# Cross-attention followed by a top-2 routed mixture-of-experts layer

A Trainium2 kernel in raw Bass, and a series of changes to it. Each change is traced through the code, then its result is given.

The attention part runs as a software pipeline over pairs of batches: `slots` unrolls the first and last slots and loops over the rest, and each engine carries out its share of several chunks per slot. The query, key and expert weights and the activations that they multiply are split into F32R halves; the split query and key projections go through `comp` into `dense`, three parts per row, and SP copies each head's rows from `dense` into `blk`, which is zero elsewhere, so that one matmul gives the scores of four heads. `by_query` scores feed the row maximum, whose negative is sent back into two rows of `blk`, and `by_key` scores feed the exponential. A later phase, driven by `tiles`, runs the experts over routed rows, and a last loop adds the two expert results to the residual. Semaphores counted per chunk and parity order the engines and the DMA transfers.

## The inputs

The reference program's inputs, by name, type and shape:

~~~text
x: float32 [64, 128, 128]
ctx_1024: float32 [64, 120, 128]
mask_BxS2_bf0: bool [64, 120]
L0_xattn_Wq: float32 [128, 128]
L0_xattn_bq: float32 [128]
L0_xattn_Wk: float32 [128, 128]
L0_xattn_bk: float32 [128]
L0_xattn_Wv: float32 [128, 128]
L0_xattn_bv: float32 [128]
L0_xattn_Wo: float32 [128, 128]
L0_xattn_bo: float32 [128]
L0_ffn_Wr: float32 [8, 128]
L0_ffn_W1: float32 [8, 128, 512]
L0_ffn_b1: float32 [8, 512]
L0_ffn_W2: float32 [8, 512, 128]
L0_ffn_b2: float32 [8, 128]
~~~

## The kernel

This version passes the check below. Parts that the changes do not touch are left out, as marked.

~~~python
from contextlib import ExitStack
import concourse.bass as bass
from concourse import mybir
F32 = mybir.dt.float32
F32R = mybir.dt.float32r
U32 = mybir.dt.uint32
I32 = mybir.dt.int32
BF16 = mybir.dt.bfloat16
ALU = mybir.AluOpType
ACT = mybir.ActivationFunctionType
AX = mybir.AxisListType
P = 128
MASKED = -float(2**100)
EPS = 1e-5
class At:
    def __init__(self, pair, parity):
        self.pair, self.parity = pair, parity
    def __add__(self, k):
        n = self.parity + k
        return At(self.pair + n // 2 if n // 2 else self.pair, n % 2)
    def count(self, each, more=0):
        return self.pair * (2 * each) + (self.parity * each + more)
    def uses(self, each, more=0):
        return self.pair * each + (each + more)
def moe_attention(nc, x, ctx, mask, Wq, bq, Wk, bk, Wv, bv, Wo, bo, Wr, W1, b1, W2, b2, out):
    B, S, D = x.shape
    KL = ctx.shape[1]
    E, _, HID = W1.shape
    H, DH = 16, 8
    G, J = 4, 4
    R = 32
    MSK, MHI, MLO = 31, 3, 7
    KIND = 4
    UNITS, PROJ = 9, 5
    NCH = B // 2
    HC = HID // P
    TB = 512
    NTOK = B * S
    TN = TB // P
    NT = (2 * NTOK + E * (TB - 1)) // TB
    REGION = NTOK + TB
    SPARE = E * REGION
    ROW = D + 4
    NOWHERE = 1 << 20
    NQ = B // TN
    SCALE = float(DH) ** -0.5
    N2 = 2 * S
    K2 = 2 * KL
    KW = 256
    with ExitStack() as st:
        sb = lambda name, shape, dt=F32: st.enter_context(nc.sbuf_tensor(name, shape, dt))
        sem = lambda name: st.enter_context(nc.semaphore(name))
        two = lambda name: [sem(f"{name}{k}") for k in range(2)]
        xres = sb("xres", [P, B, D])
        x2s = sb("x2s", [P, N2])
        ctxin = [sb(f"ctxin{k}", [KL, 2, D]) for k in range(2)]
        xn = [sb(f"xn{k}", [P, 2, D]) for k in range(2)]
# ... lines 58 to 60 left out
        xcTl = [sb(f"xcTl{k}", [P, N2 + KW], F32R) for k in range(2)]
        comp = sb("comp", [P, 4, KW], F32R)
        dense = [sb(f"dense{k}", [P, G, 2, KW], F32R) for k in range(2)]
        blk = [sb(f"blk{k}", [P, G, J, 2, KW], F32R) for k in range(2)]
        vs_all = [sb(f"vs{k}", [P, 2, H, R]) for k in range(2)]
        vs = [v[0:KL] for v in vs_all]
        NP = 4
        pt_all = [sb(f"pt{k}", [P, J, S]) for k in range(NP)]
        pt = [p[0:KL] for p in pt_all]
        mx = sb("mx", [P, 2, G, J])
        negm = [sb(f"negm{k}", [J * G * 2, 2, S], F32R) for k in range(2)]
        ots = [sb(f"ots{k}", [P, G, S]) for k in range(2)]
        rden = sb("rden", [P, G, J])
        on = sb("on", [P, H, DH])
        onT = sb("onT", [P, S])
        wq2 = [sb(f"wq{k}", [P, D], F32R) for k in ("hi", "lo")]
        wk2 = [sb(f"wk{k}", [P, D], F32R) for k in ("hi", "lo")]
        wraw = sb("wraw", [P, 4, D])
        brow = sb("brow", [2, 2, D])
        augw = sb("augw", [2, D], F32R)
        aug = [sb(f"aug{k}", [P, D], F32R) for k in "qk"]
        ones2 = sb("ones2", [P, N2], F32R)
        masku = sb("masku", [B, KL], mask.dtype)
        maskf = sb("maskf", [B, KL], F32R)
        rowsel = [sb(f"rowsel{k}", [P, 1]) for k in "qk"]
        bvb = sb("bvb", [P, D])
        bvT = sb("bvT", [P, P])
        bob = sb("bob", [P, D])
        ident = sb("ident", [P, P])
        wrT = sb("wrT", [P, E])
        wrraw = sb("wrraw", [E, D])
        stats = sb("stats", [P, 4, 6])
        mv = sb("mv", [P, 4, 2])
        ve = sb("ve", [P, 4])
        nve = sb("nve", [P, 4])
        vbits = sb("vbits", [P, 4], I32)
        ys = [sb(f"y{k}", [P, 4]) for k in range(2)]
        yy = sb("yy", [P, 4])
        vyy = sb("vyy", [P, 4])
        top = sb("top", [P, 2, 8])
        topd = sb("topd", [P, 2, 8])
        tope = sb("tope", [P, 2, 8])
        tsum = sb("tsum", [P, 2])
        tinv = sb("tinv", [P, 2])
        tidx = sb("tidx", [P, 2, 8], U32)
        pick = sb("pick", [P, 4])
        hot = sb("hot", [P, 2, 2, E], BF16)
        taken = sb("taken", [P, 2, E], BF16)
        taken2 = sb("taken2", [P, E], BF16)
# ... lines 110 to 153 left out
        NY = 4
        wflat = flat(wsp, "p k w n").bitcast(F32).rearrange("p (k b d) -> p k b d", k=NY, b=TN)
        yin = [pt_all, [wflat[:, k] for k in range(NY)]]
        bank = [st.enter_context(nc.psum_tensor(f"bank{k}", [P, 512], F32)) for k in range(8)]
# ... lines 158 to 192 left out
        xd = nc.dram_tensor("xd", (SPARE + TB, ROW), F32, kind="Internal").ap()
        yd = nc.dram_tensor("yd", (2 * NTOK, D), F32, kind="Internal").ap()
        wd = nc.dram_tensor("wd", (E, P, 4 * HID), F32R, kind="Internal").ap()
        maskd = nc.dram_tensor("maskd", (B, KL), F32R, kind="Internal").ap()
        out_done = sem("out_done")
        def slots(eng, body):
            for s in range(-2, 4):
                body(At(s // 2, s % 2), s)
            with eng.Fori(2, NCH // 2 - 2) as pair:
                body(At(pair, 0), None)
                body(At(pair, 1), None)
            for s in range(NCH - 4, NCH + 2):
                body(At(s // 2, s % 2), s)
        def tiles(eng, body):
            for t in range(-1, 4):
                body(At(t // 2, t % 2), t)
            with eng.Fori(2, NT // 2 - 1) as pair:
                body(At(pair, 0), None)
                body(At(pair, 1), None)
            for t in range(2 * (NT // 2 - 1), NT + 1):
                body(At(t // 2, t % 2), t)
        WSLOTS = {n: e for e, n in enumerate((0, 1, *range(NCH - 4, NCH + 2)))}
        def alone(eng, semaphore, value):
            if not isinstance(value, int):
                value = eng.to_reg(value)
                eng.wait_ge(ident_done, 2)
            eng.wait_ge(semaphore, value)
        def has(n, ahead):
            return n is None or 0 <= n + ahead < NT
        def third(n, ahead):
            return n is None or n + ahead >= 2
        def exists(s, back):
            return s is None or 0 <= s + back < NCH
        block = st.enter_context(nc.Block())
        @block.sync
        def _(sp):
            def load_x(c):
                sp.dma_start(xres[:, bass.ds(c.count(2), 2), :],
                             x[bass.ds(c.count(2), 2), :, :].rearrange("b s d -> s b d")).then_inc(x_in[c.parity], 16)
            load_x(At(0, 0))
            for k, w in enumerate((Wq, Wk, Wv, Wo)):
                sp.dma_start(wraw[:, k, :], w).then_inc(w_in, 16)
            for k, b in enumerate((bq, bk)):
                sp.dma_start(brow[:, k, :], b.rearrange("(a n) -> a n", a=1).to_broadcast([2, D])).then_inc(w_in, 16)
            sp.dma_start(wrraw[:, :], Wr).then_inc(w_in, 16)
            sp.dma_start(masku[:, :], mask).then_inc(mask_in, 16)
# ... lines 239 to 242 left out
            def load_ctx(c):
                sp.dma_start(ctxin[c.parity][:, :, :],
                             ctx[bass.ds(c.count(2), 2), :, :].rearrange("b s d -> s b d")).then_inc(ctx_in[c.parity], 16)
# ... lines 246 to 251 left out
            sp.wait_ge(zrow_done, 2)
            sp.dma_start(xd[SPARE:SPARE + TB, :].rearrange("(p n) w -> p n w", p=P), zrows[:, :, :]).then_inc(spare_done, 16)
            def slot(s, n):
                if n in WSLOTS:
                    e = WSLOTS[n]
                    if e >= 1:
                        sp.wait_ge(wsplit, 2 * e)
                    sp.dma_start(hid[:, 0, :], W1[e]).then_inc(wraw_in, 16)
                    sp.dma_start(hid[:, 1, :].rearrange("p (c n) -> p c n", c=HC),
                                 W2[e].rearrange("(c p) n -> p c n", p=P)).then_inc(wraw_in, 16)
                if exists(n, 4):
                    if exists(n, 2):
                        sp.wait_ge(lnx_done, s.count(1, 3))
                    load_x(s + 4)
                if exists(n, 3) and (n is None or n >= -1):
                    sp.wait_ge(tx_full, s.count(1, 2))
                    load_ctx(s + 3)
                if exists(n, 2):
                    c = s + 2
                    k = c.parity
                    if n is None or n >= 0:
                        sp.wait_ge(b_full, s.count(8, 8))
                    else:
                        sp.wait_ge(drow_set, 4)
                    sp.dma_start(dense[k][MSK:P:R, :, 1, 0:K2].bitcast(F32),
                                 maskd.bitcast(F32)[bass.ds(c.count(2), 2), :].rearrange("(a c b) k -> a c (b k)", a=1, c=1)
                                 .to_broadcast([J, G, K2])).then_inc(drow[k], 16)
                    sp.wait_ge(comp_lo, c.count(1, 1))
                    for part, src in enumerate((comp[:, 1:4:2, :], comp[:, 1:3, :], comp[:, 0:4:3, :])):
                        for g in range(G):
                            sp.dma_start(dense[k][part:P:KIND, g].bitcast(F32),
                                         src[R * g:R * g + R].bitcast(F32)).then_inc(drow[k], 16)
                    sp.wait_ge(drow[k], c.uses(16 * (1 + 3 * G)))
                    if n is not None and n < 0:
                        sp.wait_ge(pool_done, 2)
                    for j in range(J):
                        sp.dma_start(blk[k][R * j:R * j + R, :, j].bitcast(F32).rearrange("p g w n -> p g (w n)"),
                                     dense[k][R * j:R * j + R].bitcast(F32).rearrange("p g w n -> p g (w n)")).then_inc(blks[k], 16)
                if exists(n, 1):
                    c = s + 1
                    sp.wait_ge(nm_split, c.count(2, 2))
                    for half, row in enumerate((MHI, MLO)):
                        for b in range(2):
                            sp.dma_start(blk[c.parity][row:row + 1, :, :, 0, b * S:(b + 1) * S].bitcast(F32).rearrange("a g j q -> a (g j) q"),
                                         negm[c.parity][b * G * J:(b + 1) * G * J, half, :].bitcast(F32)).then_inc(mrow[c.parity], 16)
                if n in WSLOTS:
                    sp.wait_ge(wsplit, 2 * (WSLOTS[n] + 1))
                    sp.dma_start(wd[WSLOTS[n]].bitcast(F32), wsp[:].rearrange("p k w n -> p (k w n)").bitcast(F32)).then_inc(wsave, 16)
            slots(sp, slot)
            sp.wait_ge(tables, 1)
            for e in range(E):
                row = sp.value_load(tab_t[0:1, e:e + 1], min_val=0, max_val=SPARE - TB)
                sp.dma_start(xd[bass.ds(row, TB), :].rearrange("(p n) w -> p n w", p=P), zrows[:, :, :]).then_inc(tail_done, 16)
            for k in range(2):
                sp.wait_ge(scat[k], 64 * (NCH // 2))
            sp.wait_ge(wsave, 16 * E)
            sp.wait_ge(tail_done, 16 * E)
            sp.wait_ge(spare_done, 16)
            def expert(t):
                return sp.value_load(tab_e[0:1, bass.ds(t.count(1), 1)], min_val=0, max_val=E - 1)
            def step(t, n):
                ahead = range(0, 4) if n == -1 else (3,)
# ... lines 314 to 347 left out
            def load_y(k, q):
                for i in range(2):
                    sp.dma_start(yin[i][k][:, :, :],
                                 yd[bass.ds(q * TB + i * NTOK, TB), :].rearrange("(b t) d -> t b d", t=P)).then_inc(y_in[k], 16)
# ... lines 352 to 358 left out
        def _(pool):
            g = nc.gpsimd
            g.memset(ident[:, :], 0.0).then_inc(ident_done, 1)
            pool.wait_ge(ident_done, 1)
            g.affine_select(out=ident[:, :], in_=ident[:, :], compare_op=ALU.not_equal, fill=1.0, base=0,
                            pattern=[[-1, P]], channel_multiplier=1).then_inc(ident_done, 1)
            for k in range(2):
                g.memset(blk[k][:].bitcast(F32), 0.0).then_inc(pool_done, 1)
            for k in range(2):
                g.memset(vs[k][:], 0.0).then_inc(vs_zero, 1)
# ... lines 369 to 386 left out
            def slot(s, n):
# ... lines 388 to 396 left out
                if exists(n, 2):
                    k = c.parity
                    pool.wait_ge(tx_taken, c.count(1, 1))
                    if n is None or n >= 0:
                        alone(pool, w_full, s.count(UNITS, 1))
                    g.tensor_scalar(xcTh[k][:, :], xcT[k][:, :], 1.0, 0.0, ALU.mult, ALU.add).then_inc(hi_done, 1)
                    alone(pool, hi_done, c.count(1, 1))
                    g.tensor_tensor(xcTl[k][:, :], xcT[k][:, :], xcTh[k][:, :], ALU.subtract).then_inc(hl_done, 1)
                if n in WSLOTS:
                    e = WSLOTS[n]
                    pool.wait_ge(wraw_in, 32 * (e + 1))
                    if e >= 1:
                        pool.wait_ge(wsave, 16 * e)
                    g.tensor_scalar(wsp[:, 0], hid[:], 1.0, 0.0, ALU.mult, ALU.add).then_inc(wsplit, 1)
                    pool.wait_ge(wsplit, 2 * e + 1)
                    g.tensor_tensor(wsp[:, 1], hid[:], wsp[:, 0], ALU.subtract).then_inc(wsplit, 1)
                if exists(n, -1):
                    r = s + -1
                    alone(pool, ln2_done, r.count(1, 1))
                    rw = rows[r.parity]
                    g.tensor_scalar(rw[:, :, 1, 0:D], rw[:, :, 0, 0:D], 1.0, 0.0, ALU.mult, ALU.add).then_inc(rows2, 1)
                    g.tensor_scalar(rw[:, :, :, D:D + 1].bitcast(I32).rearrange("p b k a -> p (b k a)"), idf[:, :], 1.0, 0.0, ALU.mult, ALU.add).then_inc(rows2, 1)
                    alone(pool, rows2, r.count(3, 2))
                    g.tensor_scalar(idf[:, :], idf[:, :], 1.0, float(N2), ALU.mult, ALU.add).then_inc(rows2, 1)
                    alone(pool, rows2, r.count(3, 3))
                if exists(n, -2):
# ... lines 423 to 429 left out
            def keep_places(t, n, d):
                f = t + d
                alone(pool, x_tile[f.parity], f.uses(16))
                if third(n, d):
                    alone(pool, idn_done, f.count(1, -1))
                g.tensor_copy(sht[f.parity][:, :], xrow[f.parity][:, :, D + 1])
                g.tensor_copy(idt[f.parity][:, :], xrow[f.parity][:, :, D:D + 1].bitcast(I32).rearrange("p n a -> p (n a)")).then_inc(id_done, 1)
# ... lines 437 to 457 left out
        def _(dve):
            v = nc.vector
            chain = [0]
            def link(ins):
                chain[0] += 1
                ins.then_inc(dve_chain, 1)
                dve.wait_ge(dve_chain, chain[0])
            def put(ins):
                chain[0] += 1
                ins.then_inc(dve_chain, 1)
            def settle():
                dve.wait_ge(dve_chain, chain[0])
            def normalise(m, first):
# ... lines 471 to 473 left out
                if not first:
                    dve.wait_ge(on_done, s.count(2, k))
                v.reciprocal(rden[:].rearrange("p g j -> p (g j)"), src[:, :, DH]).then_inc(rc_done, 1)
                dve.wait_ge(rc_done, s.count(2, k + 1))
                if not first:
                    dve.wait_ge(ont_full, s.count(2, k))
                v.tensor_tensor(on[:], src[:, :, 0:DH],
                                rden[:].rearrange("p g (j a) -> p (g j) a", a=1).to_broadcast([P, H, DH]),
                                ALU.mult).then_inc(on_done, 1)
            def residual(m):
                s, k = m
                dve.wait_ge(wo_full, s.count(2, k + 1))
                dve.wait_ge(xbo_done, s.count(1, 0 if k < 0 else 1))
                xb = xres[:, bass.ds(s.count(2, k), 1), :].rearrange("p a d -> p (a d)")
                v.tensor_tensor(xb, small[1][:, 0:D], xb, ALU.add).then_inc(x1_done, 1)
            def slot(s, n):
                c = s + 1
                k = c.parity
                LN = 14
                def lower_qk():
                    if not exists(n, 2):
                        return
                    f = s + 2
                    dve.wait_ge(comp_hi, f.count(1, 1))
                    v.tensor_tensor(comp[:, 0:4:2, :], wide[PROJ % 3][:, :].rearrange("p (w n) -> p w n", w=2),
                                    comp[:, 1:4:2, :], ALU.subtract).then_inc(comp_lo, 1)
                def best(u):
                    b, gg = divmod(u, G)
                    i = u + (u >= PROJ)
                    dve.wait_ge(w_full, c.count(UNITS, u + 2 + (u >= PROJ and exists(n, 2))))
                    v.tensor_reduce(mx[:, b, gg, :], wide[i % 3][:, 0:J * KL].rearrange("p (j k) -> p j k", j=J),
                                    op=ALU.max, axis=AX.X).then_inc(w_free, 1)
                def newton(k):
                    if not todo:
# ... lines 508 to 523 left out
                def route(k):
# ... lines 525 to 529 left out
                    elif k == 1:
                        dve.wait_ge(top_exp, r.count(1, 1))
                        v.tensor_reduce(tsum[:, :], tope[:], op=ALU.add, axis=AX.X).then_inc(top_chain, 1)
                    elif k == 2:
                        dve.wait_ge(top_chain, r.count(6, 2))
# ... lines 535 to 542 left out
                    elif k == 4:
                        dve.wait_ge(top_chain, r.count(6, 4))
                        v.tensor_tensor(rows[r.parity][:, :, :, D + 1], tope[:, :, 0:2],
                                        tinv[:].rearrange("p (b a) -> p b a", a=1).to_broadcast([P, 2, 2]),
                                        ALU.mult).then_inc(routed, 1)
                        if exists(n, -3):
                            dve.wait_ge(pos_chain, r.count(3))
                        v.tensor_tensor(taken[:], hot[:, :, 0, :], hot[:, :, 1, :], ALU.add).then_inc(top_chain, 1)
                    else:
                        dve.wait_ge(top_chain, r.count(6, 5))
                        v.tensor_tensor(taken2[:, :], taken[:, 0, :], taken[:, 1, :], ALU.add).then_inc(top_chain, 1)
                def position(k):
                    if not exists(n, -2):
                        return
                    if k == 0:
                        dve.wait_ge(pos_full, r.count(1, 1))
                        v.tensor_tensor(place[:], small[1][:, 16:16 + 2 * E].rearrange("p (b e) -> p b e", b=2),
                                        region[:].rearrange("p (a e) -> p a e", a=1).to_broadcast([P, 2, E]), ALU.add).then_inc(pos_taken, 1)
                        v.tensor_tensor(before[:, :], before[:, :], taken2[:, :], ALU.add).then_inc(pos_chain, 1)
                    elif k == 1:
                        dve.wait_ge(pos_taken, r.count(1, 1))
# ... lines 564 to 567 left out
                    elif k == 2:
                        dve.wait_ge(pos_chain, r.count(3, 2))
                        v.tensor_reduce(posf[:, :], placed[:], op=ALU.add, axis=AX.X).then_inc(pos_chain, 1)
                    else:
                        dve.wait_ge(pos_chain, r.count(3, 3))
# ... lines 573 to 575 left out
                def norm_x():
                    if exists(n, 3):
                        f = s + 3
                        dve.wait_ge(ln_chain, (s + 3).count(LN, 14))
                        if exists(n, 1):
                            dve.wait_ge(tx_full, s.count(1, 2))
                        for b in range(2):
                            last = v.tensor_scalar(xn[f.parity][:, b:b + 1, :], xres[:, bass.ds(f.count(2, b), 1), :],
                                                   mv[:, b, 0:1], ys[1][:, b:b + 1], ALU.subtract, ALU.mult)
                        last.then_inc(lnx_done, 1)
                def norm_x1():
                    if exists(n, -1):
                        m = s + -1
                        dve.wait_ge(ln_chain, (s + 3).count(LN, 14))
                        if exists(n, -2):
                            dve.wait_ge(x2t_full, s.count(1, -1))
                        if exists(n, -3):
                            dve.wait_ge(scat[m.parity], m.uses(64, -64))
                        for b in range(2):
                            last = v.tensor_scalar(rows[m.parity][:, b:b + 1, 0, 0:D], xres[:, bass.ds(m.count(2, b), 1), :],
                                                   mv[:, 2 + b, 0:1], ys[1][:, 2 + b:3 + b], ALU.subtract, ALU.mult)
                        last.then_inc(ln2_done, 1)
# ... lines 598 to 628 left out
                if todo:
                    dve.wait_ge(ln_chain, (s + 3).count(LN, 2))
                    v.tensor_scalar(ve[:, :], mv[:, :, 1], EPS, None, ALU.add).then_inc(ln_chain, 1)
                newton(0)
                newton(1)
# ... lines 634 to 653 left out
                if exists(n, 1):
                    dve.wait_ge(nm_full, c.count(1, 1))
                    nsrc = small[0][0:J * G * 2, 0:S]
                    v.tensor_scalar(negm[k][:, 0, :], nsrc, -1.0, None, ALU.mult).then_inc(nm_split, 1)
                    dve.wait_ge(nm_split, c.count(2, 1))
                    v.scalar_tensor_tensor(negm[k][:, 1, :], nsrc, -1.0, negm[k][:, 0, :], ALU.mult, ALU.subtract).then_inc(nm_split, 1)
                if exists(n, -1):
                    alone(dve, rl_full, s.count(1))
# ... lines 662 to 665 left out
                        last = v.max(top[:, b, :], lg[:, b, :])
                    last.then_inc(top_max, 1)
                    alone(dve, top_max, s.count(1))
                    for b in range(2):
                        last = v.max_index(tidx[:, b, :], top[:, b, :], lg[:, b, :])
                    last.then_inc(rl_taken, 1)
                    v.tensor_tensor(topd[:], top[:], top[:, :, 0:1].to_broadcast([P, 2, E]), ALU.subtract).then_inc(top_sub, 1)
                position(2)
                norm_x()
                position(3)
            put(v.memset(mv[:], 1.0))
            for k in range(2):
                put(v.memset(xcT[k][:, N2 + K2:N2 + KW], 0.0))
            link(v.memset(stats[:], 1.0))
            dve.wait_ge(ident_done, 2)
            slot(At(-2, 1), -3)
            dve.wait_ge(mask_in, 16)
            v.tensor_copy(maskf[:, :], masku[:, :]).then_inc(mask_f, 1)
            put(v.memset(ones2[:].bitcast(F32), 0.0))
            for k in range(2):
                put(v.memset(aug[k][:].bitcast(F32), 0.0))
            settle()
            put(v.memset(ones2[0:2, :].bitcast(F32), 1.0))
            for k in range(2):
                put(v.memset(dense[k][:].bitcast(F32), 1.0))
            dve.wait_ge(ident_done, 2)
            put(v.tensor_reduce(rowsel[0][:, :], ident[:, MSK:P:R], op=ALU.add, axis=AX.X))
            put(v.tensor_reduce(rowsel[1][:, :], ident[:, KIND - 1:P:KIND], op=ALU.add, axis=AX.X))
            settle()
            for k in range(2):
                v.tensor_scalar(dense[k][:, :, 0], dense[k][:, :, 0].bitcast(F32), rowsel[0][:, 0:1], MASKED, ALU.mult, ALU.mult).then_inc(drow_set, 1)
                v.tensor_scalar(dense[k][:, :, 1], dense[k][:, :, 1].bitcast(F32), rowsel[1][:, 0:1], None, ALU.mult).then_inc(drow_set, 1)
            dve.wait_ge(w_in, 7 * 16)
            dve.wait_ge(bo_done, 1)
            v.tensor_copy(bvT[:, :], bank[3][:, 0:P]).then_inc(bo_done, 1)
            dve.wait_ge(w_in2, 32)
            dve.wait_ge(bo_done, 3)
            v.tensor_tensor(bob[:, :], bank[4][:, 0:D], bob[:, :], ALU.add).then_inc(bo_done, 1)
            settle()
            for k in range(2):
                link(v.tensor_scalar(augw[:, :], brow[:, k, :], ident[0:2, 1:2], None, ALU.mult))
                link(v.tensor_tensor(aug[k][0:2, :], brow[:, k, :], augw[:, :], ALU.subtract))
            for k, (raw, halves) in enumerate(((1, wk2), (0, wq2))):
                dve.wait_ge(wst_hi, k + 1)
                put(v.tensor_tensor(halves[1][:, :], wraw[:, raw, :], halves[0][:, :], ALU.subtract))
            dve.wait_ge(wr_T, 2)
            put(v.tensor_copy(bsb[:, :, 0:HC], small[0][:, E:E + E * HC].rearrange("p (e c) -> p e c", e=E)))
            put(v.tensor_copy(bsb[:, :, HC:HC + 1], small[0][:, E + E * HC:2 * E + E * HC].rearrange("p (e a) -> p e a", a=1)))
            v.tensor_copy(wrT[:, :], small[0][:, 0:E]).then_inc(prep, 1)
            dve.wait_ge(kept, 9)
            put(v.tensor_copy(tri[:, :], trif[:, :]))
            put(v.memset(ones[:, :], 1.0))
            link(v.memset(before[:, :], 0.0))
            slots(dve, slot)
            dve.wait_ge(cnt_full, 1)
            link(v.tensor_copy(cnt[:, :], small[0][0:1, 0:E]))
            link(v.tensor_tensor(over[:], cnt[:].rearrange("a (e j) -> a e j", j=1).to_broadcast([1, E, NTOK // TB]), thr[:], ALU.is_gt))
            link(v.tensor_reduce(cum[0][:, :], over[:], op=ALU.add, axis=AX.X))
            for k, step in enumerate((1, 2, 4)):
                old, new = cum[k], cum[k + 1]
                link(v.tensor_copy(new[:, 0:step], old[:, 0:step]))
                link(v.tensor_tensor(new[:, step:E], old[:, step:E], old[:, 0:E - step], ALU.add))
            link(v.tensor_tensor(past[:], tix[:], cum[3][:].rearrange("a (j e) -> a j e", j=1).to_broadcast([1, NT, E]), ALU.is_ge))
            link(v.tensor_reduce(tile_e[:, :], past[:], op=ALU.add, axis=AX.X))
            link(v.tensor_tensor(pastn[:], past[:], cum[0][:].rearrange("a (j e) -> a j e", j=1).to_broadcast([1, NT, E]), ALU.mult))
            link(v.tensor_reduce(tile_s[:, :], pastn[:], op=ALU.add, axis=AX.X))
            link(v.tensor_tensor(tile_r[0][:, :], tix[:, :, 0], tile_s[:, :], ALU.subtract))
            link(v.tensor_scalar(tile_r[1][:, :], tile_e[:, :], float(REGION), None, ALU.mult))
            link(v.scalar_tensor_tensor(tile_r[2][:, :], tile_r[0][:, :], float(TB), tile_r[1][:, :], ALU.mult, ALU.add))
            link(v.tensor_scalar(tab_r[:, :], tile_r[2][:, :], float(SPARE), None, ALU.min))
            link(v.tensor_scalar(tab_e[:, :], tile_e[:, :], float(E - 1), None, ALU.min))
            v.tensor_tensor(tab_t[:, :], cnt[:, :], region[0:1, :], ALU.add).then_inc(tables, 1)
            def lower(t, c):
                dve.wait_ge(h_val, t.count(HC, c + 1))
                v.tensor_tensor(hhl[:, 1, c, :], hid[:, c % 2, :], hhl[:, 0, c, :], ALU.subtract).then_inc(h_lo, 1)
            def lower_x(t):
                dve.wait_ge(xt_hi, t.count(1, 1))
                v.tensor_tensor(xTl[t.parity], bank[4][:, :], xTh[t.parity], ALU.subtract).then_inc(xt_lo, 1)
            def step(t, n):
                if n == -1:
                    lower_x(t + 1)
                for c in range(HC):
# ... lines 748 to 751 left out
                    if c == 2 and has(n, -1):
# ... lines 753 to 757 left out
                        v.tensor_tensor(yrow[p.parity][:], bank[6][:, :].rearrange("p (n d) -> p n d", n=TN),
                                        shn[p.parity][:].rearrange("p (n a) -> p n a", a=1).to_broadcast([P, TN, D]), ALU.mult).then_inc(yr_taken, 1)
                if has(n, 0):
                    dve.wait_ge(yt_full, t.count(1, 1))
                    if has(n, -1):
                        dve.wait_ge(yr_full, t.count(1))
                    v.tensor_scalar(yT[:, :], ysum[t.parity][:, :], b2tile[t.parity][:, 0:1], None, ALU.add).then_inc(yt_taken, 1)
            tiles(dve, step)
            def combine(k, it):
                q = it * NY + k
                dve.wait_ge(y_in[k], it * 32 + 32)
                for i, done in enumerate((fin_a, fin_b)):
                    if i:
                        dve.wait_ge(fin_a, q + 1)
                    xb = xres[:, bass.ds(q * TN, TN), :]
                    v.tensor_tensor(xb, yin[i][k][:, :, :], xb, ALU.add).then_inc(done, 1)
            with dve.Fori(0, NQ // NY) as it:
                for k in range(NY):
                    combine(k, it)
        @block.scalar
        def _(act):
            a = nc.scalar
            act.wait_ge(w_in, 7 * 16)
            for raw, halves in ((1, wk2), (0, wq2)):
                a.activation(halves[0][:, :], wraw[:, raw, :], ACT.Copy).then_inc(wst_hi, 1)
            def upper_qk(s, n):
                f = s + 2
                if n == -2:
                    act.wait_ge(w_full, 1)
                else:
                    act.wait_ge(w_full, (s + 1).count(UNITS, PROJ + 2))
                    act.wait_ge(drow[1 - f.parity], (s + 1).uses(16 * (1 + 3 * G)))
                a.activation(comp[:, 1:4:2, :], wide[PROJ % 3][:, :].rearrange("p (w n) -> p w n", w=2), ACT.Copy).then_inc(comp_hi, 1)
            def exponentials(s, t, n):
                if exists(n, 0):
                    act.wait_ge(b_full, s.count(8, t + 1))
                    if t >= NP or n != 0:
                        act.wait_ge(pv_done, s.count(8, t - NP + 1))
                    a.activation(pt[t % NP][:].rearrange("p j q -> p (j q)"), scores[t % 2][0:KL, :], ACT.Exp,
                                 scale=SCALE).then_inc(exp_done, 1)
            def slot(s, n):
                c = s + 1
                if exists(n, -1):
                    take_on(s, -1)
                for t in range(8):
                    if t < 7:
                        exponentials(s, t, n)
                    if t == 6:
                        exponentials(s, 7, n)
# ... lines 807 to 810 left out
                    if t == 2 and exists(n, 1):
# ... lines 812 to 816 left out
                        a.activation(vs[c.parity][:, :, :, 0:DH].rearrange("p b h d -> p (b h) d"),
                                     small[0][0:KL, 0:2 * D].rearrange("p (b h d) -> p (b h) d", b=2, h=H), ACT.Copy).then_inc(v_taken, 1)
                    if t == 2 and exists(n, 2):
                        f = s + 2
                        act.wait_ge(tx_full, f.count(1, 1))
                        if n is None or n >= 0:
                            act.wait_ge(hl_done, s.count(1, 1))
                            act.wait_ge(v_full, s.count(1, 1))
                        a.activation(xcT[f.parity][:, 0:N2 + K2], small[1][:, 0:N2 + K2], ACT.Copy).then_inc(tx_taken, 1)
                    if t == 6 and exists(n, 0):
                        take_on(s, 0)
                    if t == 6 and exists(n, -1):
                        act.wait_ge(x2t_full, s.count(1))
                        if n != 1:
                            act.wait_ge(rl_full, s.count(1, -1))
                        a.activation(x2s[:, :], small[0][:, 0:N2], ACT.Copy).then_inc(x2t_taken, 1)
                if exists(n, 0):
                    take_heads(s, 1, n)
# ... lines 835 to 837 left out
            def take_heads(s, b, n):
                act.wait_ge(pv_done, s.count(8, 4 * b + 4))
                if n != 0:
                    act.wait_ge(ott_full, s.count(2, b - 1))
                a.activation(ots[b][:].rearrange("p g q -> p (g q)"), heads[:, :], ACT.Copy).then_inc(ot_taken, 1)
            def take_on(s, k):
                act.wait_ge(ont_full, s.count(2, k + 1))
                if isinstance(s.pair, int) and s.count(2, k) == 0:
                    pass
                else:
                    act.wait_ge(wo_full, s.count(2, k))
                a.activation(onT[:, :], small[1][:, 0:S], ACT.Copy).then_inc(ont_taken, 1)
            slots(act, slot)
            def upper_x(t, n, d):
                f = t + d
                act.wait_ge(xt_full, f.count(1, 1))
                if third(n, d):
                    act.wait_ge(h_full, f.count(HC, -HC))
                a.activation(xTh[f.parity], bank[4][:, :], ACT.Copy).then_inc(xt_hi, 1)
            def step(t, n):
                if n == -1:
# ... lines 859 to 879 left out
        def _(pe):
            t_ = nc.tensor
            pe.wait_ge(ident_done, 2)
            pe.wait_ge(w_in, 7 * 16)
            pe.wait_ge(b_in, 32)
            t_.transpose(small[0][:, 0:E], wrraw[:, :], ident[0:E, 0:E]).then_inc(wr_T, 1)
            nb = E * (HC + 1)
            t_.transpose(small[0][:, E:E + nb], braw[:, :], ident[0:nb, 0:nb]).then_inc(wr_T, 1)
            pe.wait_ge(w_in2, 32)
            t_.transpose(bank[3][:, 0:P], bvb[:, :], ident[:, :]).then_inc(bo_done, 1)
            pe.wait_ge(bo_done, 2)
            t_.matmul(bank[4][:, 0:D], bvT[:, :], wraw[:, 3, :], start=True, stop=True).then_inc(bo_done, 1)
            def unit_free(s, i, n):
                if i >= 3:
                    if i - 3 != PROJ:
                        pe.wait_ge(w_free, (s + 1).count(2 * G, i - 2 - (i - 3 > PROJ)))
                    elif exists(n, 2):
                        pe.wait_ge(comp_lo, s.count(1, 3))
                    else:
                        pe.wait_ge(w_free, (s + 1).count(2 * G, i - 5))
                elif n != -1:
                    pe.wait_ge(w_free, s.count(2 * G, i + 6))
                elif i == PROJ % 3:
                    pe.wait_ge(comp_lo, 1)
# ... lines 904 to 918 left out
            def values(c, n):
                if n == 0:
                    pe.wait_ge(nm_split, 2)
                elif n != -1:
                    pe.wait_ge(on_done, (c + -1).count(2))
                for b in range(2):
                    last = t_.matmul(small[0][0:KL, b * D:(b + 1) * D],
                                     xcT[c.parity][:, N2 + b * KL:N2 + (b + 1) * KL], wraw[:, 2, :], start=True, stop=True)
                last.then_inc(v_full, 1)
            def turn_heads(s, k):
                pe.wait_ge(ot_taken, s.count(2, k + 1))
                for g in range(G):
                    last = t_.transpose(small[0][:, g * P:(g + 1) * P], ots[k % 2][:, g, :], ident[:, :])
                last.then_inc(ott_full, 1)
            def turn_on(s, k):
                pe.wait_ge(on_done, s.count(2, k + 1))
                t_.transpose(small[1][:, 0:S], on[:].rearrange("p h d -> p (h d)"), ident[:, :]).then_inc(ont_full, 1)
            def project_out(s, k):
                pe.wait_ge(ont_taken, s.count(2, k + 1))
                t_.matmul(small[1][:, 0:D], onT[:, :], wraw[:, 3, :], start=True, stop=True).then_inc(wo_full, 1)
            def by_query(s, u, n):
                c = s + 1
                b, g = divmod(u, G)
                i = u + (u >= PROJ)
                if u == 0:
                    pe.wait_ge(blks[c.parity], c.uses(64))
                unit_free(s, i, n)
                t_.matmul(wide[i % 3][:, 0:J * KL].rearrange("p (j k) -> p j k", j=J), dense[c.parity][:, g, 0, b * S:(b + 1) * S],
                          blk[c.parity][:, g, :, 1, b * KL:(b + 1) * KL], start=True, stop=True).then_inc(w_full, 1)
            def by_key(s, t, n):
                b, g = divmod(t, G)
                if t == 0:
                    pe.wait_ge(mrow[s.parity], s.uses(64))
                if n != 0 or t >= 2:
                    pe.wait_ge(exp_done, s.count(8, t - 1))
                t_.matmul(scores[t % 2][0:KL, :].rearrange("p (j q) -> p j q", j=J), dense[s.parity][:, g, 1, b * KL:(b + 1) * KL],
                          blk[s.parity][:, g, :, 0, b * S:(b + 1) * S], start=True, stop=True).then_inc(b_full, 1)
            def weigh(s, t, n):
                b, g = divmod(t, G)
                pe.wait_ge(exp_done, s.count(8, t + 1))
                if g == 0 and not (n == 0 and b == 0):
                    pe.wait_ge(ot_taken, s.count(2, b))
                for j in range(J):
                    last = t_.matmul(heads[R * j:R * j + R, g * S:(g + 1) * S], vs[s.parity][:, b, G * g + j, :],
                                     pt[t % NP][:, j, :], start=True, stop=True, tile_position=(0, R * j))
                last.then_inc(pv_done, 1)
# ... lines 965 to 1064 left out
            def turn_x(t, n, d):
                f = t + d
                pe.wait_ge(x_tile[f.parity], f.uses(16))
                if not (n == -1 and d == 1):
                    pe.wait_ge(xt_lo, f.count(1))
                for j in range(TN):
                    last = t_.transpose(bank[4][:, j * P:(j + 1) * P], xrow[f.parity][:, j, 0:D], ident[:, :])
                last.then_inc(xt_full, 1)
# ... lines 1073 to 1115 left out
_INS = ['x', 'ctx_1024', 'mask_BxS2_bf0', 'L0_xattn_Wq', 'L0_xattn_bq', 'L0_xattn_Wk', 'L0_xattn_bk', 'L0_xattn_Wv',
        'L0_xattn_bv', 'L0_xattn_Wo', 'L0_xattn_bo', 'L0_ffn_Wr', 'L0_ffn_W1', 'L0_ffn_b1', 'L0_ffn_W2', 'L0_ffn_b2']
def kernel(**inputs):
# ... lines 1119 to 1124 left out
    for name in _INS:
        a = _np.ascontiguousarray(inputs[name])
        arrays[f"in_{name}"] = a
        args.append(nc.dram_tensor(f"in_{name}", a.shape, _mybir.dt.from_np(a.dtype), kind="ExternalInput").ap())
    out = nc.dram_tensor("out_0", inputs["x"].shape, F32, kind="ExternalOutput").ap()
# ... lines 1130 to 1133 left out
~~~

## The check

Each version is built for the chip and then run in the instruction-level simulator with its race detector on. The run must end, and the outputs must be finite and agree with the reference within bounds. A version can fail by a data race (a PSUM bank conflict among them), a semaphore race, a deadlock, NaN or inf, wrong values, a read of memory that it has not written, or a refusal by the build. The simulator fills memory that was never written with NaN and refuses most reads of bytes that still belong to an earlier tile.

## Change 1, to the kernel above

~~~diff
--- before.py
+++ after.py
@@ -29,8 +29,8 @@
     H, DH = 16, 8
     G, J = 4, 4
     R = 32
-    MSK, MHI, MLO = 31, 3, 7
-    KIND = 4
+    MSK, MHI, MLO = 96, 100, 104
+    USED = 112
     UNITS, PROJ = 9, 5
     NCH = B // 2
     HC = HID // P
@@ -82,7 +82,6 @@
         ones2 = sb("ones2", [P, N2], F32R)
         masku = sb("masku", [B, KL], mask.dtype)
         maskf = sb("maskf", [B, KL], F32R)
-        rowsel = [sb(f"rowsel{k}", [P, 1]) for k in "qk"]
         bvb = sb("bvb", [P, D])
         bvT = sb("bvT", [P, P])
         bob = sb("bob", [P, D])
@@ -273,20 +272,20 @@
                         sp.wait_ge(b_full, s.count(8, 8))
                     else:
                         sp.wait_ge(drow_set, 4)
-                    sp.dma_start(dense[k][MSK:P:R, :, 1, 0:K2].bitcast(F32),
+                    sp.dma_start(dense[k][MSK:MSK + J, :, 1, 0:K2].bitcast(F32),
                                  maskd.bitcast(F32)[bass.ds(c.count(2), 2), :].rearrange("(a c b) k -> a c (b k)", a=1, c=1)
                                  .to_broadcast([J, G, K2])).then_inc(drow[k], 16)
                     sp.wait_ge(comp_lo, c.count(1, 1))
                     for part, src in enumerate((comp[:, 1:4:2, :], comp[:, 1:3, :], comp[:, 0:4:3, :])):
                         for g in range(G):
-                            sp.dma_start(dense[k][part:P:KIND, g].bitcast(F32),
+                            sp.dma_start(dense[k][R * part:R * part + R, g].bitcast(F32),
                                          src[R * g:R * g + R].bitcast(F32)).then_inc(drow[k], 16)
                     sp.wait_ge(drow[k], c.uses(16 * (1 + 3 * G)))
                     if n is not None and n < 0:
                         sp.wait_ge(pool_done, 2)
                     for j in range(J):
-                        sp.dma_start(blk[k][R * j:R * j + R, :, j].bitcast(F32).rearrange("p g w n -> p g (w n)"),
-                                     dense[k][R * j:R * j + R].bitcast(F32).rearrange("p g w n -> p g (w n)")).then_inc(blks[k], 16)
+                        sp.dma_start(blk[k][j:USED:J, :, j].bitcast(F32).rearrange("p g w n -> p g (w n)"),
+                                     dense[k][j:USED:J].bitcast(F32).rearrange("p g w n -> p g (w n)")).then_inc(blks[k], 16)
                 if exists(n, 1):
                     c = s + 1
                     sp.wait_ge(nm_split, c.count(2, 2))
@@ -687,14 +686,11 @@
             settle()
             put(v.memset(ones2[0:2, :].bitcast(F32), 1.0))
             for k in range(2):
-                put(v.memset(dense[k][:].bitcast(F32), 1.0))
-            dve.wait_ge(ident_done, 2)
-            put(v.tensor_reduce(rowsel[0][:, :], ident[:, MSK:P:R], op=ALU.add, axis=AX.X))
-            put(v.tensor_reduce(rowsel[1][:, :], ident[:, KIND - 1:P:KIND], op=ALU.add, axis=AX.X))
+                put(v.memset(dense[k][MSK:P, :, 0].bitcast(F32), 0.0))
+                v.memset(dense[k][MSK:P, :, 1].bitcast(F32), 1.0).then_inc(drow_set, 1)
             settle()
             for k in range(2):
-                v.tensor_scalar(dense[k][:, :, 0], dense[k][:, :, 0].bitcast(F32), rowsel[0][:, 0:1], MASKED, ALU.mult, ALU.mult).then_inc(drow_set, 1)
-                v.tensor_scalar(dense[k][:, :, 1], dense[k][:, :, 1].bitcast(F32), rowsel[1][:, 0:1], None, ALU.mult).then_inc(drow_set, 1)
+                v.memset(dense[k][MSK:MSK + J, :, 0].bitcast(F32), MASKED).then_inc(drow_set, 1)
             dve.wait_ge(w_in, 7 * 16)
             dve.wait_ge(bo_done, 1)
             v.tensor_copy(bvT[:, :], bank[3][:, 0:P]).then_inc(bo_done, 1)
@@ -703,11 +699,15 @@
             v.tensor_tensor(bob[:, :], bank[4][:, 0:D], bob[:, :], ALU.add).then_inc(bo_done, 1)
             settle()
             for k in range(2):
-                link(v.tensor_scalar(augw[:, :], brow[:, k, :], ident[0:2, 1:2], None, ALU.mult))
-                link(v.tensor_tensor(aug[k][0:2, :], brow[:, k, :], augw[:, :], ALU.subtract))
+                src = brow[:, k, :].rearrange("a (g j d) -> a g d j", g=G, j=J)
+                shaped = lambda t: t.rearrange("a (g d j) -> a g d j", g=G, j=J)
+                link(v.tensor_scalar(shaped(augw[:, :]), src, ident[0:2, 1:2], None, ALU.mult))
+                link(v.tensor_tensor(shaped(aug[k][0:2, :]), src, shaped(augw[:, :]), ALU.subtract))
             for k, (raw, halves) in enumerate(((1, wk2), (0, wq2))):
                 dve.wait_ge(wst_hi, k + 1)
-                put(v.tensor_tensor(halves[1][:, :], wraw[:, raw, :], halves[0][:, :], ALU.subtract))
+                src = wraw[:, raw, :].rearrange("p (g j d) -> p g d j", g=G, j=J)
+                hi, lo = (w[:, :].rearrange("p (g d j) -> p g d j", g=G, j=J) for w in halves)
+                put(v.tensor_tensor(lo, src, hi, ALU.subtract))
             dve.wait_ge(wr_T, 2)
             put(v.tensor_copy(bsb[:, :, 0:HC], small[0][:, E:E + E * HC].rearrange("p (e c) -> p e c", e=E)))
             put(v.tensor_copy(bsb[:, :, HC:HC + 1], small[0][:, E + E * HC:2 * E + E * HC].rearrange("p (e a) -> p e a", a=1)))
~~~

The change moves the projected rows of `dense` from every fourth partition to blocks of 32, puts the mask and maximum rows from partition 96 up, and reorders the columns that the vector engine writes to `aug` and `halves[1]`. Two things are to be checked: whether `halves[1]` holds the residue of the same column as `halves[0]`, and whether the `j:USED:J` copies give `blk` each head's rows.

`a.activation(halves[0][:, :], wraw[:, raw, :], ACT.Copy)` leaves raw column c, rounded to F32R, in column c = 32g + 4d + j. After `dve.wait_ge(wst_hi, k + 1)`, `put(v.tensor_tensor(lo, src, hi, ALU.subtract))` sets raw column 32g + 8j + d against it. So, outside the eight columns where the two orders agree, `halves[1]` is not the residue of that column. The pair stands for one weight as a sum, however, and hi + (src − hi) is src: the raw weight in (g d j) order, off by one F32R rounding of a weight-sized number. `shaped` gives `aug` that order too.

Row 32g + 4d + j of `comp` goes to partition 32·part + 4d + j of `dense`. Below 96, partitions j, j + 4, … are the 24 rows of head j; 96 + j is its mask row. `MASKED` and the mask both fill 96 to 99, and the `part` transfers end at 95. Rows 100 and 104 of `dense` hold 0 in plane 0 and 1 in plane 1, so the maximum enters `by_key` alone. Two plane-1 memsets and two `MASKED` memsets make the 4 that SP awaits on `drow_set`.

Verdict: it passes the check.

Result: the version passed the check.

## Change 2, on top of change 1

~~~diff
--- before.py
+++ after.py
@@ -284,8 +284,8 @@
                     if n is not None and n < 0:
                         sp.wait_ge(pool_done, 2)
                     for j in range(J):
-                        sp.dma_start(blk[k][j:USED:J, :, j].bitcast(F32).rearrange("p g w n -> p g (w n)"),
-                                     dense[k][j:USED:J].bitcast(F32).rearrange("p g w n -> p g (w n)")).then_inc(blks[k], 16)
+                        sp.dma_start(blk[k][R * j:R * j + R, :, j].bitcast(F32).rearrange("p g w n -> p g (w n)"),
+                                     dense[k][R * j:R * j + R].bitcast(F32).rearrange("p g w n -> p g (w n)")).then_inc(blks[k], 16)
                 if exists(n, 1):
                     c = s + 1
                     sp.wait_ge(nm_split, c.count(2, 2))
@@ -779,7 +779,8 @@
             a = nc.scalar
             act.wait_ge(w_in, 7 * 16)
             for raw, halves in ((1, wk2), (0, wq2)):
-                a.activation(halves[0][:, :], wraw[:, raw, :], ACT.Copy).then_inc(wst_hi, 1)
+                a.activation(halves[0][:, :].rearrange("p (g d j) -> p g d j", g=G, j=J),
+                             wraw[:, raw, :].rearrange("p (g j d) -> p g d j", g=G, j=J), ACT.Copy).then_inc(wst_hi, 1)
             def upper_qk(s, n):
                 f = s + 2
                 if n == -2:
~~~

The change copies `dense` to `blk` in contiguous blocks of `R` partitions per `j` instead of every `J`-th partition, and has the scalar engine write `halves[0]` in (g d j) column order. Two things are to be checked: whether `blk[k][:, :, j]` receives exactly the projected and mask rows of head `j`, and whether `halves[0]` and `halves[1]` hold their columns in one order.

`dense[k][R * part:R * part + R, g]` keeps part 0 in partitions 0 to 31, part 1 in 32 to 63 and part 2 in 64 to 95; inside each block, row 4d + j belongs to head j. The mask rows are 96 to 99. The copy now hands `blk[k][:, :, j]` partitions 32j to 32j + 31. For j = 0 these are the part-0 rows of all four heads, for j = 1 and 2 the part-1 and part-2 rows of all four, and for j = 3 the mask and constant rows with no projected row.

`by_query` and `by_key` contract all 128 partitions, so the scores under j = 0 sum the leading product over four heads, those under j = 1 and 2 hold, of the projections, only hi-by-lo cross products, and only j = 3 sees the mask. `weigh` applies these weights to the values of head `G * g + j`.

The scalar engine and the vector engine both place raw column 32g + 8j + d at 32g + 4d + j, so the halves agree. Four copies still add 64 to `blks`, so the waits are met and wrong attention reaches the output.

Verdict: it gives wrong values.

Result: the version gave wrong values.

~~~text
output 0 (64, 128, 128): relative error 2.774e-01 (under 2e-2 is asked for); farthest at (34, 56, 49): 4.010470867156982 for 1.724928379058838
~~~

## Change 3, on top of change 1

~~~diff
--- before.py
+++ after.py
@@ -779,7 +779,8 @@
             a = nc.scalar
             act.wait_ge(w_in, 7 * 16)
             for raw, halves in ((1, wk2), (0, wq2)):
-                a.activation(halves[0][:, :], wraw[:, raw, :], ACT.Copy).then_inc(wst_hi, 1)
+                a.activation(halves[0][:, :].rearrange("p (g d j) -> p g d j", g=G, j=J),
+                             wraw[:, raw, :].rearrange("p (g j d) -> p g d j", g=G, j=J), ACT.Copy).then_inc(wst_hi, 1)
             def upper_qk(s, n):
                 f = s + 2
                 if n == -2:
~~~

The change has the scalar engine write `halves[0]` of `wk2` and `wq2` through a rearranged view, so that columns stored as (g j d) land as (g d j). Two things are to be checked: whether `halves[0]`, `halves[1]` and `aug` all hold their columns in one order, and whether that order puts each head's rows where the `j:USED:J` copies take them.

The activation reads raw column 32g + 8j + d and writes column 32g + 4d + j of `halves[0]`; 4 × 8 × 4 covers all 128 columns once. `wst_hi` rises for `wk2`, then `wq2`, and the vector engine waits for 1, then 2, in that order. Its `src`, `hi` and `lo` views meet at the same position, so `halves[1]` is the residue of the very column that `halves[0]` rounded. `shaped` moves `brow` into `augw` and `aug` by the same rule, so all three share the (g d j) order.

Row 32g + 4d + j of `comp` then goes to partition 32·part + 4d + j of `dense`. The slice `j:USED:J` has 28 partitions: 24 below 96, which are 8 values of d in 3 parts of head j, then 96 + j, 100 + j, 104 + j and 108 + j. Partition 96 + j has `MASKED` in plane 0 and the mask in plane 1. The last three have 0 in plane 0 and 1 in plane 1 of `dense`, so they add nothing in `by_query`; in `by_key`, rows 100 and 104 add the negated maximum.

Verdict: it passes the check.

Result: the version passed the check.

## Change 4, to the kernel above

~~~diff
--- before.py
+++ after.py
@@ -703,11 +703,15 @@
             v.tensor_tensor(bob[:, :], bank[4][:, 0:D], bob[:, :], ALU.add).then_inc(bo_done, 1)
             settle()
             for k in range(2):
-                link(v.tensor_scalar(augw[:, :], brow[:, k, :], ident[0:2, 1:2], None, ALU.mult))
-                link(v.tensor_tensor(aug[k][0:2, :], brow[:, k, :], augw[:, :], ALU.subtract))
+                src = brow[:, k, :].rearrange("a (g j d) -> a g d j", g=G, j=J)
+                shaped = lambda t: t.rearrange("a (g d j) -> a g d j", g=G, j=J)
+                link(v.tensor_scalar(shaped(augw[:, :]), src, ident[0:2, 1:2], None, ALU.mult))
+                link(v.tensor_tensor(shaped(aug[k][0:2, :]), src, shaped(augw[:, :]), ALU.subtract))
             for k, (raw, halves) in enumerate(((1, wk2), (0, wq2))):
                 dve.wait_ge(wst_hi, k + 1)
-                put(v.tensor_tensor(halves[1][:, :], wraw[:, raw, :], halves[0][:, :], ALU.subtract))
+                src = wraw[:, raw, :].rearrange("p (g j d) -> p g d j", g=G, j=J)
+                hi, lo = (w[:, :].rearrange("p (g d j) -> p g d j", g=G, j=J) for w in halves)
+                put(v.tensor_tensor(lo, src, hi, ALU.subtract))
             dve.wait_ge(wr_T, 2)
             put(v.tensor_copy(bsb[:, :, 0:HC], small[0][:, E:E + E * HC].rearrange("p (e c) -> p e c", e=E)))
             put(v.tensor_copy(bsb[:, :, HC:HC + 1], small[0][:, E + E * HC:2 * E + E * HC].rearrange("p (e a) -> p e a", a=1)))
~~~

The change has the vector engine write `augw`, `aug` and `halves[1]` through views that reorder the columns from (g j d) to (g d j). Two things are to be checked: whether the column order of the projections matches the rows that the `R * j` block copies into `blk` take for each head, and whether `halves[1]` holds the residue of the same column as `halves[0]`.

The new views place raw column 32g + 8j + d of `brow` at column 32g + 4d + j of `aug`. In the weights, `halves[1]` at that column becomes the raw column 32g + 8j + d minus `halves[0]` there, so the sum of the halves is the raw weight in (g d j) order as well. `comp` row 32g + 4d + j is thus element d of head j.

The transfers into `dense` still go to `part:P:KIND`, so that row lands at partition part + 4(4d + j) = 16d + 4j + part. The copies for `blk` still take 32j' to 32j' + 31, which is d = 2j' and 2j' + 1 of all four heads. Every score slot j' then sums two of the eight elements from each of four heads, and `weigh` uses it for the values of head `G * g + j'`.

The scalar engine still writes `halves[0]` in raw order, so `halves[1]` holds no residue of its column outside the eight columns where the two orders agree. That costs precision only, since the sum cancels it. Every semaphore count is as in the kernel above, so nothing blocks, and wrong attention weights reach the output.

Verdict: it gives wrong values.

Result: the version gave wrong values.

~~~text
output 0 (64, 128, 128): relative error 2.621e-01 (under 2e-2 is asked for); farthest at (24, 90, 118): -1.893645167350769 for 0.329126238822937
~~~
